# A change to a kernel

A Trainium2 kernel in raw Bass. Each change is traced through the code before it is run; then its result is given, and at the end why.

## The inputs

The reference program's inputs, by name, type and shape:

~~~text
L0_attn_hidden_states: float32 [32, 256, 128]
L0_attn_rel_pos: float32 [1]
L0_attn_Wq: float32 [128, 128]
L0_attn_Wk: float32 [128, 128]
L0_attn_Wv: float32 [128, 128]
L0_attn_Wo: float32 [128, 128]
L0_ffn_w_router: float32 [16, 128]
L0_ffn_gate_up_proj: float32 [16, 128, 512]
L0_ffn_down_proj: float32 [16, 256, 128]
L0_ffn_w_gate: float32 [256, 128]
L0_ffn_w_up: float32 [256, 128]
L0_ffn_w_down: float32 [128, 256]
L1_attn_Wq: float32 [128, 128]
L1_attn_bq: float32 [128]
L1_attn_Wk: float32 [128, 128]
L1_attn_bk: float32 [128]
L1_attn_Wv: float32 [128, 128]
L1_attn_bv: float32 [128]
L1_attn_Wo: float32 [128, 128]
L1_attn_bo: float32 [128]
L1_ffn_attention_mask: float32 [4, 1, 512, 512]
L1_ffn_position_ids: int32 [4, 512]
L1_ffn_router_w: float32 [128, 1]
L1_ffn_router_b: float32 [1]
L1_ffn_wq: float32 [128, 128]
L1_ffn_wk: float32 [128, 128]
L1_ffn_wv: float32 [128, 128]
L1_ffn_wo: float32 [128, 128]
L1_ffn_w1: float32 [128, 512]
L1_ffn_w2: float32 [512, 128]
L1_ffn_ln1: float32 [128]
L1_ffn_ln2: float32 [128]
~~~

## The kernel

This version passes the check below. Parts that the changes do not touch are left out, as marked.

~~~python
from contextlib import ExitStack
import numpy as np
import concourse.bass as bass
from concourse import mybir
F32 = mybir.dt.float32
BF16 = mybir.dt.bfloat16
I32 = mybir.dt.int32
U32 = mybir.dt.uint32
ALU = mybir.AluOpType
ACT = mybir.ActivationFunctionType
AX = mybir.AxisListType
P = 128
B, S, D = 32, 256, 128
TPS = S // P
NT = B * TPS
# ... lines 16 to 23 stand in the diff
NX = NT + NE
def after(engine, sem, count):
    if isinstance(count, int) and count <= 0:
        return
    engine.wait_ge(sem, count)
def after_apart(engine, sem, count, always):
    engine.wait_ge(*always)
    after(engine, sem, count)
def pipeline(engine, steps, n, first):
    def written(it):
        for step, lag in steps:
            if 0 <= it - lag < n:
                step(it - lag, (it - lag) % 2, (it - lag) // 2)
    for it in range(first):
        written(it)
    with engine.Fori(first // 2, n // 2) as k:
        for turn in range(2):
            for step, lag in steps:
                c = turn - lag
                step(k * 2 + c, c % 2, k + c // 2)
    for it in range(n, n + 1 + max(lag for _, lag in steps)):
        written(it)
FIRST = 8
X_PARTS = (1, 4, 8, B)
class Memory:
# ... lines 49 to 57 left out
    def sbuf(self, name, shape, dtype=F32):
        return self.ctx.enter_context(self.nc.sbuf_tensor(name, shape, dtype))
    def psum(self, name, shape, dtype=F32):
        return self.ctx.enter_context(self.nc.psum_tensor(name, shape, dtype))
    def sem(self, name):
        self.sems.append(self.nc.alloc_semaphore(name))
        return self.sems[-1]
def retention_phase(nc, w, keep):
    with Memory(nc) as m:
        x_sb, h2_all, h2T_all, logits_all = keep["x"], keep["h2"], keep["h2T"], keep["logits"]
        ident = keep["ident"]
# ... lines 69 to 116 stand in the diff
        qk_done = m.sem("r_qk_done")
        kv_done = m.sem("r_kv_done")
        qT_copied = m.sem("r_qT_copied")
# ... lines 120 to 127 stand in the diff
        score_done = m.sem("r_score_done")
        oT_sum = m.sem("r_oT_sum")
        oT_copied = m.sem("r_oT_copied")
        y_done = m.sem("r_y_done")
        x1_done = m.sem("r_x1_done")
        stats2_part = m.sem("r_stats2_part")
# ... lines 134 to 139 stand in the diff
        h2T_copied = m.sem("r_h2T_copied")
        h2T_kept = m.sem("r_h2T_kept")
        logits_sum = m.sem("r_logits_sum")
        logits_kept = m.sem("r_logits_kept")
# ... lines 144 to 151 stand in the diff
            for part, end in enumerate(X_PARTS):
# ... lines 153 to 192 stand in the diff
                    pool.wait_ge(prepared, PREPARED)
                nc.gpsimd.tensor_copy(h2_all[:, bass.ds(s * TPS, TPS), :], h2[:, p]).then_inc(h2_kept, 1)
            def keep_h2T(s, p, r):
# ... lines 196 to 205 stand in the diff
                if isinstance(s, int) and s < FIRST:
                    for part, end in enumerate(X_PARTS):
                        if s == (X_PARTS[part - 1] if part else 0) or s == FIRST - 1 and end > FIRST:
                            dve.wait_ge(x_loaded[part], 16)
# ... lines 210 to 300 stand in the diff
                after(act, logits_sum, s - 1)
                nc.scalar.copy(h2T[:, p], ps_tail[:, 0:S]).then_inc(h2T_copied, 1)
            def copy_logits(s, p, r):
# ... lines 304 to 328 stand in the diff
                ins.then_inc(kv_done, 1)
# ... lines 330 to 387 stand in the diff
    gap = i[None, :] - i[:, None]
    decay = np.where(gap >= 0, gamma[:, None, None] ** np.maximum(gap, 0), 0.0).transpose(1, 0, 2)
# ... lines 390 to 400 stand in the diff
    padded = np.zeros((groups, P // RPAD, RPAD, D), wo.dtype)
    padded[:, :, :size] = wo.reshape(groups, P // RPAD, size, D)
    return np.ascontiguousarray(padded.reshape(groups, P, D).transpose(1, 0, 2))
EB = EF // P
PAIR = 2
GATHER_SIZES = (2, 2, 2, 4, 4, 4, 4, 6, 6, 6, 6, 6, 6, 6)
GATHERS = [range(sum(GATHER_SIZES[:n]), sum(GATHER_SIZES[:n + 1])) for n in range(len(GATHER_SIZES))]
assert sum(GATHER_SIZES) == NT
def gather_tiles(nc, keep, n):
    for t in GATHERS[n]:
        nc.gpsimd.indirect_dma_start(keep["h2"][:, t, :], None, keep["sorted_out"],
                                     bass.IndirectOffsetOnAxis(ap=keep["slot"][:, t:t + 1], axis=0)
                                     ).then_inc(keep["gathered"][n], 16)
def mixture_phase(nc, w, keep):
    with Memory(nc) as m:
        x_sb, h2_all, h2T_all, logits = keep["x"], keep["h2"], keep["h2T"], keep["logits"]
        ident, w_up = keep["ident"], keep["expert_up"]
        sorted_in, sorted_out = keep["sorted_in"], keep["sorted_out"]
        before = m.sbuf("m_before", [P, P])
# ... lines 420 to 426 left out
        score = m.sbuf("m_score", [P, NT])
# ... lines 428 to 435 left out
        tiles = m.sbuf("m_tiles", [P, NE])
# ... lines 437 to 451 left out
        bank = [banks[:, i] for i in range(8)]
        loaded = m.sem("m_loaded")
# ... lines 454 to 460 left out
        score_done = m.sem("m_score_done")
# ... lines 462 to 481 left out
        LOADS = 5
        block = m.ctx.enter_context(nc.Block())
        @block.sync
        def _(sp):
            for to, name in ((before, "before"), (rank, "rank"), (tile_no, "tile_no"), (shared_up, "shared_up"),
                             (shared_down, "shared_down")):
                sp.dma_start(to[:], w[name]).then_inc(loaded, 16)
            sp.dma_start(w_down[:], w["ed"]).then_inc(down_loaded, 16)
            for name, to in keep["late"].items():
                sp.dma_start(to[:], w[name]).then_inc(late_loaded, 16)
# ... lines 492 to 505 left out
            sp.wait_ge(loaded, 16 * LOADS)
# ... lines 507 to 524 left out
        def _(dve):
# ... lines 526 to 534 left out
            dve.wait_ge(loaded, 16 * LOADS)
# ... lines 536 to 565 left out
            dve.wait_ge(score_done, 1)
            def scale(s, p, r):
                some = h2_all[:, bass.ds(s * TPS, TPS), :]
                nc.vector.tensor_tensor(some, some, score[:, bass.ds(s * TPS, TPS)].unsqueeze(2)
                                        .to_broadcast([P, TPS, D]), ALU.mult).then_inc(scaled, 1)
# ... lines 571 to 580 left out
            def gated(s, p, r):
                after(dve, gate_done, s + 1)
                after(dve, down_done, s - 1)
                nc.vector.tensor_tensor(hidden[:, p], gate[:, p], bank[2 + p].rearrange("p (f s) -> p f s", f=EB),
                                        ALU.mult).then_inc(hidden_done, 1)
            def add_shared(s, p, r):
                after(dve, down_done, s + 1)
                some = x_sb[:, bass.ds(s * TPS, TPS), :]
                nc.vector.tensor_tensor(some, some, bank[4 + p][:, 0:S].rearrange("p (t d) -> p t d", t=TPS),
                                        ALU.add).then_inc(shared_added, 1)
# ... lines 591 to 627 left out
        def _(pe):
# ... lines 629 to 665 left out
            def read_experts(use):
                def step(t, p, r):
                    _, experts[use] = nc.values_load_multi_w_load_instructions(
                        expert_i[0:1, bass.ds(t * PAIR, PAIR)], engines=[mybir.EngineType.PE], min_val=0, max_val=NE - 1)
# ... lines 670 to 701 left out
AH, AD = 16, D // 16
HALVES = 2
HH = AH // HALVES
PARTS = 3
# ... lines 706 to 708 left out
UNIT = 4
M_UNITS = AH // UNIT * TPS
PT_RING = 4
APAD = 32
AG = AH // 4
# ... lines 714 to 726 left out
def after_most(engine, sem, count, most):
    after(engine, sem, min(count, most) if isinstance(count, int) else count)
def attention_phase(nc, w, keep, out):
    with Memory(nc) as m:
        x_sb, given = keep["x"], keep["h2"]
        ident = keep["ident"]
        gathered = keep["gathered"]
        late = keep["late"]
        wq, wk, wv, wo = late["a_wq"], late["a_wk"], late["a_wv"], late["a_wo"]
        bq, bk, bv, bo, router = late["a_bq"], late["a_bk"], late["a_bv"], late["a_bo"], late["d_rw"]
        bq_scaled = m.sbuf("a_bq_scaled", [P, 1])
        ident_b = m.sbuf("a_ident_b", [P, P], BF16)
        zeros = m.sbuf("a_zeros", [P, 1])
# ... lines 740 to 743 left out
        mv = m.sbuf("a_mv", [P, 2, TPS, 2])
        ve = m.sbuf("a_ve", [P, TPS])
        rstd = m.sbuf("a_rstd", [P, 2, TPS])
        minus_mean = m.sbuf("a_minus_mean", [P, TPS])
        shift = m.sbuf("a_shift", [P, 2, TPS])
        h = m.sbuf("a_h", [P, 2, TPS, D])
        hT = m.sbuf("a_hT", [P, 2, S])
        qk = m.sbuf("a_qk", [P, 2, 2, S])
        rest = m.sbuf("a_rest", [P, 2, S])
        part = m.sbuf("a_part", [P, 2, 2, PARTS, S], BF16)
# ... lines 754 to 758 left out
        v_pad = m.sbuf("a_v_pad", [P, 2, TPS, AH, APAD])
# ... lines 760 to 767 left out
        oT = m.sbuf("a_oT", [P, 2, S])
# ... lines 769 to 787 left out
        stats_done = m.sem("a_stats_done")
        ve_done = m.sem("a_ve_done")
        rstd_done = m.sem("a_rstd_done")
        shift_done = m.sem("a_shift_done")
        h_done = m.sem("a_h_done")
        hT_done = m.sem("a_hT_done")
        hT_copied = m.sem("a_hT_copied")
        qk_done = m.sem("a_qk_done")
        qk_copied = m.sem("a_qk_copied")
        v_done = m.sem("a_v_done")
        v_copied = m.sem("a_v_copied")
# ... lines 799 to 818 left out
        oT_copied = m.sem("a_oT_copied")
# ... lines 820 to 837 left out
        def _(sp):
# ... lines 839 to 842 left out
            def store_parts(s, p, r):
                after(sp, part_step, 8 * (s + 1))
                for half in range(HALVES):
                    after(sp, filled[p][half], twice(8 * FILLS, r))
                    rows = slice(half * HH * AD, (half + 1) * HH * AD)
                    sp.dma_start(part_dram[p, half].rearrange("w a r s -> r (w a) s"),
                                 part[rows, p].rearrange("r w a s -> r (w a) s")).then_inc(part_stored[p][half], 16)
            def fill(half):
                def step(s, p, r):
                    after(sp, part_stored[p][half], 16 * (r + 1))
                    after(sp, e_filled, ((s - 2) * 4 + 2 * half + 2) * (M_UNITS // 8) * 2)
                    for a in range(PARTS):
                        sp.dma_start(q_stack[a * PARTS * AD:(a + 1) * PARTS * AD, p, half],
                                     part_dram[p, half, 0, a].rearrange("(d h) s -> d (h s)", d=AD).unsqueeze(0)
                                     .to_broadcast([PARTS, AD, HH * S])).then_inc(filled[p][half], 16)
                    sp.dma_start(k_stack[0:QK_ROWS, p, half],
                                 part_dram[p, half, 1].rearrange("b (d h) s -> (b d) (h s)", d=AD).unsqueeze(0)
                                 .to_broadcast([PARTS, PARTS * AD, HH * S])).then_inc(filled[p][half], 16)
                return step
            def store_max(half):
                def step(s, p, r):
                    after(sp, maxT_copied, HALVES * s + half + 1)
                    after(sp, max_in[p][half], 16 * r)
                    sp.dma_start(max_dram[p, half].rearrange("(c s) -> c s", s=S), max_T[:, half]
                                 ).then_inc(max_stored[p][half], 16)
                return step
            def fill_max(half):
                def step(s, p, r):
                    after(sp, max_stored[p][half], 16 * (r + 1))
                    sp.dma_start(q_stack[QK_ROWS:EXP_ROWS, p, half],
                                 max_dram[p, half].rearrange("(a n) -> a n", a=PARTS)).then_inc(max_in[p][half], 16)
# ... lines 874 to 922 left out
            def inv_std(s, p, r):
                inv_std_of(s, p, stats_done, mv, ve, minus_mean, ve_done, rstd, rstd_done, shift, shift_done, h_done)
# ... lines 925 to 941 left out
                def step(s, p, r):
                    after(pool, m_read, M_UNITS * s + (half + 1) * M_UNITS // 2)
                    after(pool, maxT_done, HALVES * (s - 1) + half + 1)
                    split(max_step, 8 * s + 4 * half, neg_max[:, p, half], max_rest[:], max_part[:, half, :, 0],
                          max_part[:, half, :, 1], max_part[:, half, :, 2], [P, TPS, HH])
# ... lines 947 to 989 left out
                def step(s, p, r):
                    after(dve, m_filled, M_UNITS * s + j + 1)
                    if j % 4 == 0:
                        after(dve, max_step, 8 * (s - 2) + 4 * half + 4)
                    nc.vector.tensor_reduce(neg_max[:, p, half, t, g * UNIT:(g + 1) * UNIT], slots[SLOT_OF["m", j]][:],
                                            AX.X, ALU.max, negate=True).then_inc(m_read, 1)
                return step
            def normalise(t):
                def step(s, p, r):
                    after(dve, otok_done, TPS * s + t + 1)
                    o = ps_misc[:].rearrange("p (h e) -> p h e", h=AH)
                    nc.vector.reciprocal(inv_sum[:, t], o[:, :, AD]).then_inc(inv_done, 1)
                    after(dve, inv_done, TPS * s + t + 1)
                    if t == 0:
                        after(dve, oT_done, s - 1)
                    nc.vector.tensor_tensor(o_tok[:, p, t], o[:, :, 0:AD],
                                            inv_sum[:, t].unsqueeze(2).to_broadcast([P, AH, AD]), ALU.mult
                                            ).then_inc(otok_copied, 1)
# ... lines 1008 to 1044 left out
            def norm(s, p, r):
                after(act, shift_done, s + 1)
                after(act, hT_done, s - 1)
                for t in range(TPS):
                    ins = nc.scalar.activation(h[:, p, t], x_sb[:, s * TPS + t, :], ACT.Identity,
                                               bias=shift[:, p, t:t + 1], scale=rstd[:, p, t:t + 1])
                ins.then_inc(h_done, 1)
# ... lines 1052 to 1057 left out
                def step(s, p, r):
                    after(act, maxT_done, HALVES * s + half + 1)
                    after(act, max_stored[1 - p][half], 16 * (r + p))
                    nc.scalar.copy(max_T[:, half], ps_misc[:].bitcast(BF16)[0:PARTS * HH, 0:S]).then_inc(maxT_copied, 1)
                return step
            def exponential(j):
                def step(s, p, r):
                    after(act, e_filled, M_UNITS * s + j + 1)
                    after(act, o_done, AG * s + j // 2 - 1)
                    nc.scalar.activation(pT[:, j % PT_RING], slots[SLOT_OF["e", j]][:], ACT.Exp).then_inc(e_read, 1)
                return step
            def copy_o(half):
                def step(s, p, r):
                    after(act, o_done, AG * s + 2 * half + 2)
                    after(act, otok_done, TPS * s)
                    nc.scalar.copy(oT_pad[:, 2 * half:2 * half + 2], ps_o[:]).then_inc(o_copied, 1)
# ... lines 1074 to 1103 left out
                def step(s, p, r):
                    if j % 4 == 0:
                        after(pe, filled[p][half], 16 * FILLS * (r + 1))
                    free_slot("m", j, s)
                    for q in range(UNIT):
                        head = g * UNIT + q
                        ins = nc.tensor.matmul(slots[SLOT_OF["m", j]][:, q],
                                               q_stack[0:QK_ROWS, p, half, head, t * P:(t + 1) * P],
                                               k_stack[0:QK_ROWS, p, half, head], start=True, stop=True)
                    ins.then_inc(m_filled, 1)
# ... lines 1114 to 1163 left out
                def step(s, p, r):
                    after(pe, max_step, 8 * s + 4 * half + 4)
                    misc_free(f"max{half}", s)
                    for t in range(TPS):
                        ins = nc.tensor.transpose(ps_misc[:].bitcast(BF16)[0:PARTS * HH, t * P:(t + 1) * P],
                                                  max_part[:, half, t].rearrange("p a h -> p (a h)"), ident_b[:])
                    ins.then_inc(maxT_done, 1)
                return step
            def by_token(t):
                def step(s, p, r):
                    if t == 0:
                        after(pe, o_copied, HALVES * (s + 1))
                    misc_free(f"token{t}", s)
                    for g in range(AG):
                        ins = nc.tensor.transpose(ps_misc[:, g * P:(g + 1) * P], oT_pad[:, g, t * P:(t + 1) * P],
                                                  ident[:])
                    ins.then_inc(otok_done, 1)
# ... lines 1181 to 1232 left out
def routed_phase(nc, w, keep, out):
    with Memory(nc) as m:
        work, w_tok = keep["h2"], keep["w_tok"]
        ident = keep["ident"]
# ... lines 1237 to 1248 left out
        rows = m.sbuf("d_rows", [P, G], I32)
# ... lines 1250 to 1274 left out
        rstd = m.sbuf("d_rstd", [P, G])
# ... lines 1276 to 1279 left out
        v_pad = m.sbuf("d_v_pad", [P, G, AH, APAD])
        qT = m.sbuf("d_qT", [P, G, P])
        kT = m.sbuf("d_kT", [P, G, P])
# ... lines 1283 to 1286 left out
        oT = m.sbuf("d_oT", [P, 2, AG, P])
        ps = m.psum("d_ps", [P, G, 512])
        loaded = m.sem("d_loaded")
# ... lines 1290 to 1306 left out
        rstd_done = m.sem("d_rstd_done")
# ... lines 1308 to 1311 left out
        v_copied = m.sem("d_v_copied")
# ... lines 1313 to 1317 left out
        score_done = m.sem("d_score_done")
# ... lines 1319 to 1327 left out
        oT_copied = m.sem("d_oT_copied")
        y_done = m.sem("d_y_done")
        x1_done = m.sem("d_x1_done")
# ... lines 1331 to 1393 left out
        def _(dve):
# ... lines 1395 to 1482 left out
            for half, gs in enumerate(halves):
                dve.wait_ge(score_done, (half + 1) * HG)
# ... lines 1485 to 1510 left out
            v.tensor_tensor(x1[:], h_sel[:], ps[:, :, 0:D], ALU.add).then_inc(x1_done, 1)
            dve.wait_ge(x1_done, 1)
# ... lines 1513 to 1515 left out
            dve.wait_ge(rstd_done, 3)
            v.tensor_tensor(square[:], x1[:], by_token(rstd), ALU.mult).then_inc(xn_done, 1)
            for gs in halves:
# ... lines 1519 to 1521 left out
                v.tensor_tensor(square[:, gs], xn[:, gs], x_sel[:, gs], ALU.add).then_inc(result_done, 1)
        @block.scalar
        def _(act):
            for g in range(G):
                act.wait_ge(xnT_done, g + 1)
                nc.scalar.activation(xnT[:, g], ps[:, g, 0:P], ACT.Copy, scale=t["d_ln1"][:]).then_inc(xnT_copied, 1)
            act.wait_ge(preset, 4)
            for g in range(G):
                act.wait_ge(qkv_done, g + 1)
                nc.scalar.copy(v_pad[:, g, :, 0:AD], ps[:, g, 2 * D:3 * D].rearrange("p (h e) -> p h e", h=AH)
                               ).then_inc(v_copied, 1)
# ... lines 1533 to 1537 left out
            for g in range(G):
                act.wait_ge(qkT_done, g + 1)
                nc.scalar.mul(qT[:, g], ps[:, g, 0:P], AD ** -0.5)
                nc.scalar.copy(kT[:, g], ps[:, g, P:2 * P]).then_inc(qkT_copied, 1)
            for g in range(G):
                act.wait_ge(maskT_done, g + 1)
                nc.scalar.copy(mask_T[:, g].rearrange("p c i -> p (c i)"), ps[:, g, 0:S]).then_inc(maskT_copied, 1)
            for g in range(G):
                act.wait_ge(mask_done, g + 1)
                nc.scalar.copy(mask[:, g], ps[:, g, 0:SEL]).then_inc(mask_read, 1)
# ... lines 1548 to 1551 left out
            for g in range(G):
                act.wait_ge(oT_done, g + 1)
                after(act, y_done, g - 1)
                nc.scalar.copy(oT[:, g % 2].rearrange("p a i -> p (a i)"), ps[:, g]).then_inc(oT_copied, 1)
            for g in range(G):
                act.wait_ge(xnT_done, G + g + 1)
                nc.scalar.activation(xnT[:, g], ps[:, g, 0:P], ACT.Copy, scale=t["d_ln2"][:]).then_inc(xnT_copied, 1)
# ... lines 1559 to 1564 left out
        def _(pe):
# ... lines 1566 to 1582 left out
            def transpose_xn(n, xn):
                pe.wait_ge(xn_done, n + 1)
                for g in range(G):
                    nc.tensor.transpose(ps[:, g, 0:P], xn[:, g], ident[:]).then_inc(xnT_done, 1)
# ... lines 1587 to 1611 left out
            for g in range(G):
# ... lines 1613 to 1617 left out
                ins.then_inc(score_done, 1)
            def transpose_and_output(g):
                pe.wait_ge(oT_copied, g + 1)
# ... lines 1621 to 1633 left out
            pe.wait_ge(x1_done, 1)
            transpose_xn(1, square)
            pe.wait_ge(loaded, 2 * 16)
# ... lines 1637 to 1647 left out
def constants4():
# ... lines 1649 to 1651 left out
    return {"d_own_head": f(p[:, None] // AD == np.arange(AH)), "d_row": f(b * S), "d_row_ids": f(np.minimum(b, IDS - 1) * S),
            "d_pick": f(np.arange(B)[:, None, None] == g[None, None, :] * GB + np.arange(GB)[None, :, None]),
            "d_real": f((p % SEL != SEL - 1)[:, None]), "d_column": f(p[:, None] + P * np.arange(TPS)),
            "d_inv": f(np.broadcast_to(1.0 / np.float32(10000.0) ** (np.arange(0, AD, 2, dtype=np.float32) / AD),
                                       (P, AD // 2)))}
def two_layers(nc, w, out):
    with Memory(nc) as m:
        internal = lambda name, rows: nc.dram_tensor(name, (rows, D), F32, kind="Internal").ap()
        keep = {"x": m.sbuf("x", [P, NT, D]), "h2": m.sbuf("h2", [P, NT, D]), "ident": m.sbuf("ident", [P, P]),
# ... lines 1661 to 1670 left out
def layouts(inputs):
    a0 = {k[8:]: v for k, v in inputs.items() if k.startswith("L0_attn_")}
    f0 = {k[7:]: v for k, v in inputs.items() if k.startswith("L0_ffn_")}
    a1 = {k[8:]: v for k, v in inputs.items() if k.startswith("L1_attn_")}
    f1 = {k[7:]: v for k, v in inputs.items() if k.startswith("L1_ffn_")}
# ... lines 1676 to 1682 stand in the diff
         "shared_down": f0["w_down"].T.reshape(EB, P, D).transpose(1, 0, 2),
         "a_wq": by_half(a1["Wq"].T), "a_wk": by_half(a1["Wk"].T), "a_wv": a1["Wv"].T, "a_wo": a1["Wo"].T,
         "a_bq": by_half(a1["bq"][None]).T, "a_bk": by_half(a1["bk"][None]).T,
         "a_bv": on_all(a1["bv"]).T, "a_bo": on_all(a1["bo"]),
         "d_rw": on_all(f1["router_w"][:, 0]), "d_rb": on_all(f1["router_b"]),
         "d_wqkv": np.concatenate([f1["wq"], f1["wk"], f1["wv"]], 1), "d_wo": pad_heads(f1["wo"], AD),
# ... lines 1689 to 1692 left out
    return {name: np.ascontiguousarray(a) for name, a in w.items()}
def kernel(**inputs):
# ... lines 1695 to 1698 left out
    for name, a in layouts({k: np.asarray(v) for k, v in inputs.items()}).items():
# ... lines 1700 to 1705 left out
~~~

## The check

Each version is built for the chip and then run in the instruction-level simulator with its race detector on. The run must end, and the outputs must be finite and agree with the reference within bounds. A version can fail by a data race, a semaphore race, a deadlock, NaN or inf, wrong values, a read of memory that it has not written, or a refusal by the build. The simulator fills memory that was never written with NaN and refuses most reads of bytes that still belong to an earlier tile.

## Change 1, to the kernel above

~~~diff
--- before.py
+++ after.py
@@ -16,8 +16,8 @@
 LN_EPS = 1e-5
 RH, RD = 8, D // 8
 RPAD = 32
-RG = RH * RPAD // P
-RQ = P // RPAD
+RT = P // RPAD
+PAR = RPAD // RD
 NE = 16
 EF = 256
 ZERO_DMA = 1024
@@ -69,48 +69,54 @@
         wq = m.sbuf("r_wq", [P, D])
         wk = m.sbuf("r_wk", [P, D])
         wv = m.sbuf("r_wv", [P, D])
-        wo = m.sbuf("r_wo", [P, RG, D])
+        wo = m.sbuf("r_wo", [P, D])
         router = m.sbuf("r_router", [P, NE])
         decay = m.sbuf("r_decay", [P, RH, P])
         q_decay = m.sbuf("r_q_decay", [P, P])
+        q_scale = m.sbuf("r_q_scale", [P, PAR])
         k_decay = m.sbuf("r_k_decay", [P, D])
-        own_head = m.sbuf("r_own_head", [P, RH, RPAD])
+        own_head = m.sbuf("r_own_head", [P, D])
         half = m.sbuf("r_half", [P, TPS])
         eps = m.sbuf("r_eps", [P, TPS])
+        zeros = m.sbuf("r_zeros", [P, TPS])
         stats = m.sbuf("r_stats", [P, 2, 2, TPS, 6])
         mv1 = m.sbuf("r_mv1", [P, 2, TPS, 2])
         mv2 = m.sbuf("r_mv2", [P, 2, TPS, 2])
         ve1 = m.sbuf("r_ve1", [P, TPS])
         ve2 = m.sbuf("r_ve2", [P, TPS])
+        minus_mean1 = m.sbuf("r_minus_mean1", [P, TPS])
+        minus_mean2 = m.sbuf("r_minus_mean2", [P, TPS])
         rstd1 = m.sbuf("r_rstd1", [P, 2, TPS])
         rstd2 = m.sbuf("r_rstd2", [P, 2, TPS])
+        shift1 = m.sbuf("r_shift1", [P, 2, TPS])
+        shift2 = m.sbuf("r_shift2", [P, 2, TPS])
         h = m.sbuf("r_h", [P, 2, TPS, D])
         hT = m.sbuf("r_hT", [P, 2, S])
-        qT = m.sbuf("r_qT", [P, 2, S])
+        qT = m.sbuf("r_qT", [P, 2, PAR, S])
         kT = m.sbuf("r_kT", [P, 2, S])
-        q_spread = m.sbuf("r_q_spread", [P, 2, RH, S])
-        v_pad = m.sbuf("r_v_pad", [P, 2, TPS, RH, RPAD])
+        v_pad = m.sbuf("r_v_pad", [P, 2, TPS, RT, PAR * PAR, RD])
         k_tok = m.sbuf("r_k_tok", [P, 2, D])
+        q_sum = m.sbuf("r_q_sum", [P, P])
         q_late = m.sbuf("r_q_late", [P, 2, P])
-        state = m.sbuf("r_state", [P, 2, RH, RPAD])
-        score = m.sbuf("r_score", [P, 2, TPS * RG, RQ, P])
-        oT = m.sbuf("r_oT", [P, 2, RG, S])
+        state = m.sbuf("r_state", [P, 2, D])
+        score = m.sbuf("r_score", [P, 2, RT, TPS, PAR, P])
+        oT = m.sbuf("r_oT", [P, 2, S])
         h2 = m.sbuf("r_h2", [P, 2, TPS, D])
         h2T = m.sbuf("r_h2T", [P, 2, S])
-        ps_hT = m.psum("ps_hT", [P, S])
+        ps_score = [m.psum(f"ps_score{j}", [P, TPS, PAR, P]) for j in range(RT)]
         ps_qk = m.psum("ps_qk", [P, 2, S])
-        ps_kv = m.psum("ps_kv", [P, 3, D])
-        ps_score = [m.psum(f"ps_score{i}", [P, RQ, P]) for i in range(2)]
-        ps_state = m.psum("ps_state", [P, RH * RPAD])
-        ps_oT = m.psum("ps_oT", [P, RG, S])
+        ps_kv = m.psum("ps_kv", [P, 4, D])
+        ps_turns = m.psum("ps_turns", [P, 2, S])
         ps_tail = m.psum("ps_tail", [P, 512])
         loaded = m.sem("r_loaded")
+        loaded_late = m.sem("r_loaded_late")
         x_loaded = [m.sem(f"r_x_loaded{i}") for i in range(len(X_PARTS))]
         zeroed = m.sem("r_zeroed")
         stats1_part = m.sem("r_stats1_part")
         stats1_done = m.sem("r_stats1_done")
         ve1_done = m.sem("r_ve1_done")
         rstd1_done = m.sem("r_rstd1_done")
+        shift1_done = m.sem("r_shift1_done")
         h_done = m.sem("r_h_done")
         hT_done = m.sem("r_hT_done")
         hT_copied = m.sem("r_hT_copied")
@@ -120,8 +126,8 @@
         kT_copied = m.sem("r_kT_copied")
         v_copied = m.sem("r_v_copied")
         k_tok_done = m.sem("r_k_tok_done")
+        q_sum_done = m.sem("r_q_sum_done")
         q_late_done = m.sem("r_q_late_done")
-        q_spread_done = [m.sem(f"r_q_spread_done{i}") for i in range(2)]
         state_sum = m.sem("r_state_sum")
         state_done = m.sem("r_state_done")
         score_sum = m.sem("r_score_sum")
@@ -134,6 +140,7 @@
         stats2_done = m.sem("r_stats2_done")
         ve2_done = m.sem("r_ve2_done")
         rstd2_done = m.sem("r_rstd2_done")
+        shift2_done = m.sem("r_shift2_done")
         h2_done = m.sem("r_h2_done")
         h2_kept = m.sem("r_h2_kept")
         h2T_done = m.sem("r_h2T_done")
@@ -144,8 +151,10 @@
         zero_rows = h2_all[:].rearrange("p t d -> p (t d)")[:, NT * D - ZERO_DMA:]
         PREPARED = 16 * (1 + NX * D // ZERO_DMA)
         prepared = m.sem("r_prepared")
-        LOADS = 10
-        UNITS = TPS * RG
+        FIRST_LOADS = ((ident, "ident"), (wq, "r_wq"), (wk, "r_wk"), (wv, "r_wv"), (q_scale, "q_scale"), (k_decay, "k_decay"))
+        LATE_LOADS = ((decay, "decay"), (own_head, "own_head"), (q_decay, "q_decay"), (wo, "r_wo"), (router, "router"))
+        LOADED, LOADED_LATE = 16 * len(FIRST_LOADS), 16 * len(LATE_LOADS)
+        v_own = lambda p, tiles: v_pad[:, p, tiles, :, 0:PAR * PAR:PAR * PAR - 1]
         block = m.ctx.enter_context(nc.Block())
         @block.sync
         def _(sp):
@@ -153,40 +162,37 @@
                 tiles = slice(TPS * X_PARTS[part - 1] if part else 0, TPS * end)
                 sp.dma_start(x_sb[:, tiles], w["x"][:, tiles]).then_inc(x_loaded[part], 16)
                 if part == 0:
-                    for to, name in ((wq, "r_wq"), (wk, "r_wk"), (wv, "r_wv"), (ident, "ident"), (k_decay, "k_decay"),
-                                     (q_decay, "q_decay"), (decay, "decay"), (own_head, "own_head"), (wo, "r_wo"),
-                                     (router, "router")):
+                    for to, name in FIRST_LOADS:
                         sp.dma_start(to[:], w[name]).then_inc(loaded, 16)
-            sp.wait_ge(zeroed, 5)
-            def spread_q(s, p, r):
-                after(sp, qT_copied, s + 1)
-                after(sp, score_sum, UNITS * (s - 1))
-                for head in range(RH):
-                    rows = slice(head * RD, (head + 1) * RD)
-                    sp.dma_start(q_spread[rows, p, head, :], qT[rows, p, :]).then_inc(q_spread_done[p], 16)
-            pipeline(sp, [(spread_q, 3)], B, FIRST)
-            sp.wait_ge(loaded, 16 * LOADS)
-            for done in q_spread_done:
-                sp.wait_ge(done, 16 * RH * B // 2)
+                if part == 1:
+                    for to, name in LATE_LOADS:
+                        sp.dma_start(to[:], w[name]).then_inc(loaded_late, 16)
+            sp.wait_ge(loaded, LOADED)
+            sp.wait_ge(loaded_late, LOADED_LATE)
         @block.gpsimd
         def _(pool):
-            nc.gpsimd.memset(zero_rows, 0.0).then_inc(zeroed, 1)
             nc.gpsimd.memset(half[:], -0.5).then_inc(zeroed, 1)
             nc.gpsimd.memset(eps[:], LN_EPS).then_inc(zeroed, 1)
-            nc.gpsimd.memset(v_pad[:], 0.0).then_inc(zeroed, 1)
-            nc.gpsimd.memset(q_spread[:], 0.0).then_inc(zeroed, 1)
-            pool.wait_ge(zeroed, 5)
-            def inv_std(s, p, mv, stats_done, ve, ve_done, rstd, done, used):
+            nc.gpsimd.memset(zeros[:], 0.0).then_inc(zeroed, 1)
+            pool.wait_ge(zeroed, 3)
+            def inv_std(s, p, mv, stats_done, ve, minus_mean, ve_done, rstd, rstd_done, shift, shift_done, used):
                 after(pool, stats_done, s + 1)
-                after(pool, done, s)
+                after(pool, rstd_done, s)
                 nc.gpsimd.tensor_tensor(ve[:], mv[:, p, :, 1], eps[:], ALU.add).then_inc(ve_done, 1)
-                after(pool, ve_done, s + 1)
+                after(pool, shift_done, s)
+                nc.gpsimd.tensor_tensor(minus_mean[:], zeros[:], mv[:, p, :, 0], ALU.subtract).then_inc(ve_done, 1)
+                after(pool, ve_done, 2 * (s + 1))
                 after(pool, used, s - 1)
-                nc.gpsimd.tensor_tensor(rstd[:, p], ve[:], half[:], ALU.pow).then_inc(done, 1)
+                nc.gpsimd.tensor_tensor(rstd[:, p], ve[:], half[:], ALU.pow).then_inc(rstd_done, 1)
+                after(pool, rstd_done, s + 1)
+                nc.gpsimd.tensor_tensor(shift[:, p], minus_mean[:], rstd[:, p], ALU.mult).then_inc(shift_done, 1)
             def inv_std1(s, p, r):
-                inv_std(s, p, mv1, stats1_done, ve1, ve1_done, rstd1, rstd1_done, h_done)
+                inv_std(s, p, mv1, stats1_done, ve1, minus_mean1, ve1_done, rstd1, rstd1_done, shift1, shift1_done, h_done)
+                if isinstance(s, int) and s == 0:
+                    nc.gpsimd.memset(v_pad[:], 0.0).then_inc(zeroed, 1)
+                    nc.gpsimd.memset(zero_rows, 0.0).then_inc(zeroed, 1)
             def inv_std2(s, p, r):
-                inv_std(s, p, mv2, stats2_done, ve2, ve2_done, rstd2, rstd2_done, h2_done)
+                inv_std(s, p, mv2, stats2_done, ve2, minus_mean2, ve2_done, rstd2, rstd2_done, shift2, shift2_done, h2_done)
             def keep_h2(s, p, r):
                 after(pool, h2_done, s + 1)
                 if isinstance(s, int) and s == B - ZERO_DMA // (TPS * D):
@@ -196,10 +202,15 @@
                 after(pool, h2T_copied, s + 1)
                 nc.gpsimd.tensor_copy(h2T_all[:, bass.ds(s * S, S)], h2T[:, p]).then_inc(h2T_kept, 1)
             def decay_q(s, p, r):
+                if isinstance(s, int) and s == 0:
+                    pool.wait_ge(loaded_late, LOADED_LATE)
                 after(pool, qT_copied, s + 1)
+                after(pool, q_late_done, s)
+                nc.gpsimd.tensor_tensor(q_sum[:], qT[:, p, 0, P:], qT[:, p, 1, P:], ALU.add).then_inc(q_sum_done, 1)
+                after(pool, q_sum_done, s + 1)
                 after(pool, oT_sum, s - 1)
-                nc.gpsimd.tensor_tensor(q_late[:, p], qT[:, p, P:], q_decay[:], ALU.mult).then_inc(q_late_done, 1)
-            pipeline(pool, [(keep_h2T, 6), (decay_q, 4), (inv_std1, 1), (inv_std2, 5), (keep_h2, 6)], B, FIRST)
+                nc.gpsimd.tensor_tensor(q_late[:, p], q_sum[:], q_decay[:], ALU.mult).then_inc(q_late_done, 1)
+            pipeline(pool, [(keep_h2, 6), (decay_q, 3), (inv_std1, 0), (keep_h2T, 6), (inv_std2, 4)], B, FIRST)
         @block.vector
         def _(dve):
             def stats1_of(s, p, r):
@@ -210,91 +221,96 @@
                 for t in range(TPS):
                     nc.vector.bn_stats(stats[:, 0, p, t], x_sb[:, s * TPS + t, :]).then_inc(stats1_part, 1)
             def settle1(s, p, r):
+                after(dve, shift1_done, s - 1)
                 after(dve, stats1_part, TPS * (s + 1))
             def moments1(s, p, r):
                 for t in range(TPS):
                     ins = nc.vector.bn_aggr(mv1[:, p, t], stats[:, 0, p, t])
                 ins.then_inc(stats1_done, 1)
-            def norm1(s, p, r):
-                after(dve, rstd1_done, s + 1)
-                after(dve, hT_done, s - 1)
-                for t in range(TPS):
-                    ins = nc.vector.tensor_scalar(h[:, p, t], x_sb[:, s * TPS + t, :], mv1[:, p, t, 0:1],
-                                                  rstd1[:, p, t:t + 1], ALU.subtract, ALU.mult)
-                ins.then_inc(h_done, 1)
-            def decayed(s, p, r):
+            def decayed_k(s, p, r):
                 if isinstance(s, int) and s == 0:
-                    dve.wait_ge(loaded, 16 * LOADS)
+                    dve.wait_ge(loaded, LOADED)
                 after(dve, kv_done, s + 1)
-                after(dve, v_copied, s + 1)
                 after(dve, state_sum, s - 1)
                 nc.vector.tensor_tensor(k_tok[:, p], ps_kv[:, 0], k_decay[:], ALU.mult).then_inc(k_tok_done, 1)
             def mask_state(s, p, r):
                 after(dve, state_sum, s + 1)
                 after(dve, oT_sum, s - 1)
-                nc.vector.tensor_tensor(state[:, p], ps_state[:].rearrange("p (h e) -> p h e", h=RH), own_head[:],
-                                        ALU.mult).then_inc(state_done, 1)
-            def decay_scores(s, p, r):
-                after(dve, oT_sum, s - 1)
-                for u in range(UNITS):
-                    after(dve, score_sum, UNITS * s + u + 1)
-                    g = u % RG
-                    nc.vector.tensor_tensor(score[:, p, u], ps_score[u % 2][:], decay[:, g * RQ:(g + 1) * RQ],
-                                            ALU.mult).then_inc(score_done, 1)
+                nc.vector.tensor_tensor(state[:, p], ps_kv[:, 3], own_head[:], ALU.mult).then_inc(state_done, 1)
+            def decay_scores(tile):
+                def step(s, p, r):
+                    if isinstance(s, int) and s == 0 and tile == 0:
+                        dve.wait_ge(loaded_late, LOADED_LATE)
+                    after(dve, score_sum, RT * s + tile + 1)
+                    if tile == 0:
+                        after(dve, oT_sum, s - 1)
+                    own = decay[:, tile * PAR:(tile + 1) * PAR].unsqueeze(1).to_broadcast([P, TPS, PAR, P])
+                    nc.vector.tensor_tensor(score[:, p, tile], ps_score[tile][:], own, ALU.mult).then_inc(score_done, 1)
+                return step
             def residual(s, p, r):
                 after(dve, y_done, s + 1)
                 tiles = x_sb[:, bass.ds(s * TPS, TPS), :]
                 nc.vector.tensor_tensor(tiles, tiles, ps_tail[:, 0:S].rearrange("p (t d) -> p t d", t=TPS),
                                         ALU.add).then_inc(x1_done, 1)
             def stats2_of(s, p, r):
-                after_apart(dve, x1_done, s + 1, (loaded, 16 * LOADS))
+                after_apart(dve, x1_done, s + 1, (loaded, LOADED))
                 for t in range(TPS):
                     nc.vector.bn_stats(stats[:, 1, p, t], x_sb[:, s * TPS + t, :]).then_inc(stats2_part, 1)
             def settle2(s, p, r):
+                after(dve, shift2_done, s - 1)
                 after(dve, stats2_part, TPS * (s + 1))
             def moments2(s, p, r):
                 for t in range(TPS):
                     ins = nc.vector.bn_aggr(mv2[:, p, t], stats[:, 1, p, t])
                 ins.then_inc(stats2_done, 1)
-            def norm2(s, p, r):
-                after(dve, rstd2_done, s + 1)
-                after(dve, h2T_done, s - 1)
-                after(dve, h2_kept, s - 1)
-                for t in range(TPS):
-                    ins = nc.vector.tensor_scalar(h2[:, p, t], x_sb[:, s * TPS + t, :], mv2[:, p, t, 0:1],
-                                                  rstd2[:, p, t:t + 1], ALU.subtract, ALU.mult)
-                ins.then_inc(h2_done, 1)
-            pipeline(dve, [(decayed, 3), (mask_state, 4), (decay_scores, 4), (residual, 5), (stats2_of, 5),
-                           (stats1_of, 0), (settle2, 5), (settle1, 0), (norm1, 1), (moments2, 5), (moments1, 0),
-                           (norm2, 5)], B, FIRST)
+            D_ = [(decay_scores(tile), 3) for tile in range(RT)]
+            pipeline(dve, [D_[0], D_[1], (mask_state, 3), D_[2], (stats1_of, 0), D_[3], (settle1, 0), (residual, 4),
+                           (moments1, 0), (stats2_of, 4), (settle2, 4), (decayed_k, 2), (moments2, 4)], B, FIRST)
         @block.scalar
         def _(act):
-            act.wait_ge(zeroed, 4)
             def prepare(s, p, r):
                 if isinstance(s, int) and s == FIRST - 2:
                     nc.scalar.dma_start(keep["expert_up"][:], w["eu"]).then_inc(prepared, 16)
                     sorted_rows = keep["sorted_in"].rearrange("(p r) d -> p (r d)", p=P)
                     for at in range(0, NX * D, ZERO_DMA):
                         nc.scalar.dma_start(sorted_rows[:, at:at + ZERO_DMA], zero_rows).then_inc(prepared, 16)
+            def norm(s, p, h, rstd, shift, done):
+                for t in range(TPS):
+                    ins = nc.scalar.activation(h[:, p, t], x_sb[:, s * TPS + t, :], ACT.Identity,
+                                               bias=shift[:, p, t:t + 1], scale=rstd[:, p, t:t + 1])
+                ins.then_inc(done, 1)
+            def norm1(s, p, r):
+                after(act, shift1_done, s + 1)
+                after(act, hT_done, s - 1)
+                norm(s, p, h, rstd1, shift1, h_done)
+            def norm2(s, p, r):
+                after(act, shift2_done, s + 1)
+                after(act, h2T_done, s - 1)
+                after(act, h2_kept, s - 1)
+                norm(s, p, h2, rstd2, shift2, h2_done)
             def copy_qkv(s, p, r):
+                if isinstance(s, int) and s == 0:
+                    act.wait_ge(loaded, LOADED)
+                    act.wait_ge(zeroed, 5)
                 after(act, qk_done, s + 1)
-                after(act, q_spread_done[p], 16 * RH * r)
                 after(act, q_late_done, s - 1)
-                nc.scalar.mul(qT[:, p], ps_qk[:, 0], RD ** -0.5).then_inc(qT_copied, 1)
-                after(act, score_sum, UNITS * (s - 1))
+                after(act, score_sum, RT * (s - 1))
                 nc.scalar.copy(kT[:, p], ps_qk[:, 1]).then_inc(kT_copied, 1)
+                for u in range(PAR):
+                    ins = nc.scalar.activation(qT[:, p, u], ps_qk[:, 0], ACT.Copy, scale=q_scale[:, u:u + 1])
+                ins.then_inc(qT_copied, 1)
                 after(act, kv_done, s + 1)
                 after(act, oT_sum, s - 1)
-                nc.scalar.copy(v_pad[:, p, :, :, 0:RD],
-                               ps_kv[:, 1:3].rearrange("p t (h e) -> p t h e", h=RH)).then_inc(v_copied, 1)
+                nc.scalar.copy(v_own(p, slice(0, TPS)).rearrange("p t j a e -> p (t j) a e"),
+                               ps_kv[:, 1:3].rearrange("p t (j a e) -> p (t j) a e", j=RT, a=PAR)).then_inc(v_copied, 1)
             def copy_oT(s, p, r):
                 after(act, oT_sum, s + 1)
                 after(act, y_done, s - 1)
-                nc.scalar.copy(oT[:, p], ps_oT[:]).then_inc(oT_copied, 1)
+                nc.scalar.copy(oT[:, p], ps_turns[:, 1]).then_inc(oT_copied, 1)
             def copy_hT(s, p, r):
                 after(act, hT_done, s + 1)
                 after(act, kv_done, s - 1)
-                nc.scalar.copy(hT[:, p], ps_hT[:]).then_inc(hT_copied, 1)
+                nc.scalar.copy(hT[:, p], ps_turns[:, 0]).then_inc(hT_copied, 1)
             def copy_h2T(s, p, r):
                 after(act, h2T_done, s + 1)
                 after(act, h2T_kept, s - 1)
@@ -304,25 +320,26 @@
                 after(act, logits_sum, s + 1)
                 nc.scalar.copy(logits_all[:, bass.ds(s * TPS, TPS), :],
                                ps_tail[:, 0:TPS * NE].rearrange("p (t e) -> p t e", t=TPS)).then_inc(logits_kept, 1)
-            pipeline(act, [(copy_qkv, 3), (prepare, 0), (copy_h2T, 6), (copy_oT, 5), (copy_logits, 6), (copy_hT, 2)], B, FIRST)
+            pipeline(act, [(norm1, 1), (copy_oT, 4), (copy_h2T, 6), (norm2, 5), (copy_hT, 1), (copy_qkv, 2),
+                           (copy_logits, 6), (prepare, 0)], B, FIRST)
             act.wait_ge(prepared, PREPARED)
         @block.tensor
         def _(pe):
-            pe.wait_ge(loaded, 16 * LOADS)
+            pe.wait_ge(loaded, LOADED)
             def transpose_h(s, p, r):
                 after(pe, h_done, s + 1)
                 after(pe, hT_copied, s)
-                for t in range(TPS):
-                    ins = nc.tensor.transpose(ps_hT[:, t * P:(t + 1) * P], h[:, p, t], ident[:])
+                after(pe, oT_copied, s - 2)
+                for t in range(TPS):
+                    ins = nc.tensor.transpose(ps_turns[:, 0, t * P:(t + 1) * P], h[:, p, t], ident[:])
                 ins.then_inc(hT_done, 1)
             def project(s, p, r):
                 after(pe, hT_copied, s + 1)
                 after(pe, qT_copied, s)
-                after(pe, kT_copied, s)
-                nc.tensor.matmul(ps_qk[:, 0], wq[:], hT[:, p], start=True, stop=True)
-                nc.tensor.matmul(ps_qk[:, 1], wk[:], hT[:, p], start=True, stop=True).then_inc(qk_done, 1)
-                after(pe, k_tok_done, s)
+                nc.tensor.matmul(ps_qk[:, 1], wk[:], hT[:, p], start=True, stop=True)
+                nc.tensor.matmul(ps_qk[:, 0], wq[:], hT[:, p], start=True, stop=True).then_inc(qk_done, 1)
                 after(pe, v_copied, s)
+                after(pe, state_done, s)
                 nc.tensor.matmul(ps_kv[:, 0], hT[:, p, 0:P], wk[:], start=True, stop=True)
                 for t in range(TPS):
                     ins = nc.tensor.matmul(ps_kv[:, 1 + t], hT[:, p, t * P:(t + 1) * P], wv[:], start=True, stop=True)
@@ -330,58 +347,59 @@
             def sum_state(s, p, r):
                 after(pe, k_tok_done, s + 1)
                 after(pe, v_copied, s + 1)
-                after(pe, state_done, s)
-                nc.tensor.matmul(ps_state[:], k_tok[:, p], v_pad[:, p, 0], start=True, stop=True).then_inc(state_sum, 1)
-            def scores(units):
-                def step(s, p, r):
-                    after(pe, kT_copied, s + 1)
-                    after(pe, q_spread_done[p], 16 * RH * (r + 1))
-                    for u in units:
-                        c, g = u // RG, u % RG
-                        after(pe, score_done, UNITS * s + u - 1)
-                        nc.tensor.matmul(ps_score[u % 2][:], kT[:, p, c * P:(c + 1) * P],
-                                         q_spread[:, p, g * RQ:(g + 1) * RQ, c * P:(c + 1) * P],
-                                         start=True, stop=True).then_inc(score_sum, 1)
-                return step
+                nc.tensor.matmul(ps_kv[:, 3], k_tok[:, p], v_own(p, 0), start=True, stop=True).then_inc(state_sum, 1)
+            def scores(s, p, r):
+                after(pe, kT_copied, s + 1)
+                after(pe, qT_copied, s + 1)
+                after(pe, score_done, RT * s)
+                for c in range(TPS):
+                    for tile in range(RT):
+                        rows = slice(tile * RPAD, (tile + 1) * RPAD)
+                        ins = nc.tensor.matmul(ps_score[tile][:, c], kT[rows, p, c * P:(c + 1) * P],
+                                               qT[rows, p, :, c * P:(c + 1) * P], start=True, stop=True)
+                        if c == TPS - 1:
+                            ins.then_inc(score_sum, 1)
             def sum_values(s, p, r):
                 after(pe, q_late_done, s + 1)
                 after(pe, state_done, s + 1)
-                after(pe, score_done, UNITS * (s + 1))
+                after(pe, score_done, RT * (s + 1))
                 after(pe, oT_copied, s)
-                last = P * (TPS - 1)
-                for g in range(RG):
-                    nc.tensor.matmul(ps_oT[:, g, last:], state[:, p, g * RQ:(g + 1) * RQ], q_late[:, p],
-                                     start=g == 0, stop=False, skip_group_check=True)
+                after_most(pe, hT_copied, s + 3, B)
+                nc.tensor.matmul(ps_turns[:, 1, P:], state[:, p], q_late[:, p], start=True, stop=False,
+                                 skip_group_check=True)
                 for c in range(TPS):
-                    for g in range(RG):
-                        for q in range(RQ):
-                            rows = slice(q * RPAD, (q + 1) * RPAD)
-                            ins = nc.tensor.matmul(ps_oT[rows, g, c * P:(c + 1) * P], v_pad[:, p, c, g * RQ + q],
-                                                   score[:, p, c * RG + g, q], start=False,
-                                                   stop=c == TPS - 1 and g == RG - 1, skip_group_check=True)
+                    for a in range(PAR):
+                        for tile in range(RT):
+                            rows = slice(tile * RPAD, (tile + 1) * RPAD)
+                            ins = nc.tensor.matmul(ps_turns[rows, 1, c * P:(c + 1) * P],
+                                                   v_pad[:, p, c, tile, a * PAR:(a + 1) * PAR],
+                                                   score[:, p, tile, c, a], start=False,
+                                                   stop=c == TPS - 1 and a == PAR - 1, skip_group_check=True)
                 ins.then_inc(oT_sum, 1)
             def output(s, p, r):
                 after(pe, oT_copied, s + 1)
-                after(pe, logits_kept, s)
-                for t in range(TPS):
-                    for g in range(RG):
-                        ins = nc.tensor.matmul(ps_tail[:, t * D:(t + 1) * D], oT[:, p, g, t * P:(t + 1) * P], wo[:, g],
-                                               start=g == 0, stop=g == RG - 1)
+                after(pe, h2T_copied, s - 1)
+                after(pe, logits_kept, s - 2)
+                for t in range(TPS):
+                    ins = nc.tensor.matmul(ps_tail[:, t * D:(t + 1) * D], oT[:, p, t * P:(t + 1) * P], wo[:],
+                                           start=True, stop=True)
                 ins.then_inc(y_done, 1)
             def transpose_h2(s, p, r):
                 after(pe, h2_done, s + 1)
-                after(pe, x1_done, s + 1)
+                after_most(pe, x1_done, s + 2, B)
+                after(pe, logits_kept, s)
                 for t in range(TPS):
                     ins = nc.tensor.transpose(ps_tail[:, t * P:(t + 1) * P], h2[:, p, t], ident[:])
                 ins.then_inc(h2T_done, 1)
             def route(s, p, r):
                 after(pe, h2T_copied, s + 1)
+                after_most(pe, x1_done, s + 3, B)
                 for t in range(TPS):
                     ins = nc.tensor.matmul(ps_tail[:, t * NE:(t + 1) * NE], h2T[:, p, t * P:(t + 1) * P], router[:],
                                            start=True, stop=True)
                 ins.then_inc(logits_sum, 1)
-            pipeline(pe, [(sum_state, 4), (transpose_h2, 6), (scores((0, 1)), 4), (route, 6), (scores((2, 3)), 4),
-                           (output, 5), (project, 2), (sum_values, 4), (transpose_h, 1)], B, FIRST)
+            pipeline(pe, [(sum_values, 4), (transpose_h2, 6), (scores, 3), (sum_state, 3), (transpose_h, 1), (output, 4),
+                           (project, 2), (route, 6)], B, FIRST)
 def constants():
     gamma = (1.0 - np.exp2(-5.0 - np.arange(RH))).astype(np.float32).astype(np.float64)
     i = np.arange(P)
@@ -390,11 +408,10 @@
     head = np.arange(D) // RD
     q_decay = gamma[head][:, None] ** (i[None, :] + 1)
     k_decay = gamma[head][None, :] ** (P - 1 - i[:, None])
-    own = np.zeros((P, RH, RPAD))
-    for c in range(D):
-        own[c, head[c], :RD] = 1.0
+    own = head[:, None] == head[None, :]
+    q_scale = (head[:, None] % PAR == np.arange(PAR)[None, :]) * RD ** -0.5
     f = lambda a: np.ascontiguousarray(a, dtype=np.float32)
-    return {"decay": f(decay), "q_decay": f(q_decay), "k_decay": f(k_decay), "own_head": f(own),
+    return {"decay": f(decay), "q_decay": f(q_decay), "k_decay": f(k_decay), "own_head": f(own), "q_scale": f(q_scale),
             "ident": f(np.eye(P))}
 def pad_heads(wo, size):
     groups = D // size * RPAD // P
@@ -1676,7 +1693,7 @@
     on_all = lambda v: np.broadcast_to(v[None], (P,) + v.shape)
     w = {**constants(), **constants2(), **constants4(),
          "x": a0["hidden_states"].reshape(NT, P, D).transpose(1, 0, 2),
-         "r_wq": a0["Wq"], "r_wk": a0["Wk"], "r_wv": a0["Wv"], "r_wo": pad_heads(a0["Wo"], RD),
+         "r_wq": a0["Wq"], "r_wk": a0["Wk"], "r_wv": a0["Wv"], "r_wo": a0["Wo"],
          "router": f0["w_router"].T, "eu": f0["gate_up_proj"].transpose(1, 0, 2),
          "ed": f0["down_proj"].reshape(NE, EB, P, D).transpose(2, 0, 1, 3),
          "shared_up": np.stack([f0["w_gate"].T, f0["w_up"].T], 1).reshape(P, 2, EB, P),
~~~

### Trace

1. Hunks, in order.
 - Constants: RT = 4 and PAR = 2 replace RG and RQ.
 - Buffers: `wo` unpadded; new `q_scale`, `zeros`, `minus_mean*`, `shift*`, `q_sum`; `qT` gains a PAR axis; `q_spread` goes; `v_pad`, `state`, `score`, `oT` reshaped.
 - PSUM: four `ps_score`, `ps_qk`, `ps_kv` (now 4 slots, the state included), `ps_turns` (hT and oT), `ps_tail`.
 - Semaphores: `loaded_late`, `shift1_done`, `shift2_done`, `q_sum_done` added; `q_spread_done` removed.
 - SP: loads split, spread DMAs removed.
 - Pool: shift computed, two memsets moved, `decay_q` in two steps.
 - DVE: norms removed, `decayed` becomes `decayed_k`, score decay per tile.
 - ACT: norms added, qT copied twice.
 - PE: all steps revised, lags changed.
 - Host: `own_head`, `q_scale`, `r_wo`.

2. PSUM space. `ps_score[j]` is 2·2·128·4 = 2048 bytes, four banks. `ps_qk`, `ps_kv` (4·128·4), `ps_turns` and `ps_tail` are 2048 bytes each. The total is exactly 8 banks. SBUF loses `q_spread` (16 KiB per partition) and gains less.

3. Arithmetic. `0:PAR*PAR:PAR*PAR-1` selects cells 0 and 3. For a=0, cells 0,1 hold (v of head 2j, zero); for a=1, cells 2,3 hold (zero, v of head 2j+1). The 32 output rows come out in natural head order, which the unpadded `wo` needs. `q_scale` keeps heads of parity u; `q_sum` adds both halves back. These are right.

4. Late loads. Does PE read `wo` or `router` without waiting on `loaded_late`? `sum_values(0)` needs `q_late_done`, and Pool executed `pool.wait_ge(loaded_late, LOADED_LATE)` before it; `output` and `route` come later. `mask_state(0)` follows D_[0], which waits for `own_head`. `q_scale` is under `act.wait_ge(loaded, LOADED)`, 96 = 6·16. All covered.

5. Zeroing. Three memsets give `zeroed` 3; `v_pad` and `zero_rows` raise it to 5 after `inv_std1(0)`. ACT waits for 5 in `copy_qkv(0)` at it=2, before `v_pad` is written and before `prepare` at it=6. `keep_h2(28)` falls in the epilogue at it=34, where s is an int and waits on `prepared`.

6. `ps_turns` holds two tenants. `sum_values(s)` runs at it=s+4 after transposes up to s+2, and waits `hT_copied` s+3, capped at B. `transpose_h(s)` follows `sum_values(s-3)` and waits `oT_copied` s-2. Both match exactly. The start=True matmul clears the bank's bits, and the start=False matmuls then overwrite at a=0 and add at a=1; no transpose falls inside the step. The Trainium skill's PSUM page makes zero regions per bank and quadrant, so this group is sound.

7. `ps_tail`. `transpose_h2(s)` follows `output(s+1)` and `route(s-1)`: waits x1 s+2 and logits s. `route(s)` follows `output(s+2)`: x1 s+3. `output(s)` follows `transpose_h2(s-2)` and `route(s-3)`: h2T s-1, logits s-2. Each tenant has one reader, finished before the next write.

8. Row tiles. `scores` uses 32-row operands at partitions 0, 32, 64, 96, each writing its own bank, so no two row tiles share one. `score_sum` rises once per tile after c=1, and PE completes matmuls in program order. `after(pe, score_done, RT * s)` frees all four banks.

9. Pool and norm reuse. `ve_done` reaches 2(s+1) after both operations. `rstd[:, p]` is rewritten only after `h_done` s-1. `settle1` waits `shift1_done` s-1, so mv1 of s-2 has been read. At s=2, does `stats1_of` overwrite stats that `moments1(0)` still reads? Both are on VectorE, and `settle1(1)` has waited for `stats1_part` 4, raised by `stats1_of(1)` behind `moments1(0)`, so the earlier reads are complete; no stale read arises.

10. Deadlock, trip it=12. PE `sum_values(8)` needs only results of trip 11. `transpose_h(11)` needs ACT's `norm1(11)`, fed by Pool trip 11, and `oT_copied` 9, fed by the `sum_values(8)` just issued. `project(10)` needs `state_done` 10 from `mask_state(9)`, fed by this trip's `sum_state(9)`. `route(6)` needs x1 9, from `residual(8)` after `output(8)`. No cycle. In the last trips the `after_most` caps stop waits beyond B.

11. `ps_kv` bank. PE writers: `project(s)` waits `v_copied` s and `state_done` s; the latter implies k_tok of s-1. `sum_state(s)` waits `k_tok_done` and `v_copied` s+1. So PE is ordered against both readers. `mask_state(s)` reads slot 3 after `sum_state(s)`, hence after the v copy, and the next v write waits for it.

12. What orders the two readers of slots 0 to 2? DVE `decayed_k(s)` waits `kv_done` s+1 and `state_sum` s-1, then reads `ps_kv[:, 0]`. ACT `copy_qkv(s)` waits `kv_done` s+1 and `oT_sum` s-1, then reads `ps_kv[:, 1:3]`. The removed line in `decayed` was `after(dve, v_copied, s + 1)`; it was what put the DVE read after the ACT read.

13. Could another wait order them? At s=0 both older counts are ≤ 0, so both are released by `kv_done` 1. At s=10, `state_sum` 9 and `oT_sum` 9 concern older tiles. ACT waits on nothing from `decayed_k(s)` before its v copy, and DVE on nothing from that copy. Both read all 128 partitions of one 2 KiB bank. The Trainium skill's PSUM page says ScalarE-read against VectorE-read on one bank and quadrant raises the collision, disjoint columns included. ACT usually starts later, behind kT and two qT copies, but that is timing and not order.

14. Weighing. Deadlock, values, loads and the other bank hand-overs close. The `ps_kv` reader pair lost its only ordering, on every tile from s=0. The forecast is a PSUM bank conflict between `decayed_k` and the v copy in `copy_qkv`; the remaining doubt is whether two reads of disjoint columns are reported.

Verdict before the run: it fails with a data race (chance of passing: 35 in 100).

### Result

The version failed with a data race.

~~~text
PsumBankConflict: PSUM bank conflict (core 0): Activation READ(ps_kv) and the earlier DVE READ(ps_kv) both use PSUM bank 5, partitions 0-31, and nothing orders them: the earlier instruction is DVE instruction #13 and engine Activation is only synchronized with DVE instructions through #8.
Prior Instruction I-451 : DVE TensorTensor wait:S[r_kv_done]>=1 out=[dt.float32@r_k_tok_set:[[256, 128], [1, 128]]] in=[dt.float32@ps_kv_set:[[512, 128], [1, 128]], dt.float32@r_k_decay_set:[[128, 128], [1, 128]]] op=AluOpType.mult  update:S[r_k_tok_done]++1
Current Instruction I-867 : ACT TensorCopy wait:S[r_kv_done]>=1 out=[dt.float32@r_v_pad_set:[[1024, 128], [64, 8], [48, 2], [1, 16]]] in=[dt.float32@ps_kv_set+128:[[512, 128], [1, 256]]]  update:S[r_v_copied]++1
~~~

## Trying a fix

Steps 12 and 13 found this: DVE instruction #13 is `decayed_k(0)`, the Activation read at `ps_kv_set+128` the v copy, both released by `r_kv_done` at 1. Restoring the removed `v_copied` wait orders them; both results already gate `sum_state`. No other printed reader pair shares this slip.

~~~diff
--- before.py
+++ after.py
@@ -232,4 +232,5 @@
                     dve.wait_ge(loaded, LOADED)
                 after(dve, kv_done, s + 1)
+                after(dve, v_copied, s + 1)
                 after(dve, state_sum, s - 1)
                 nc.vector.tensor_tensor(k_tok[:, p], ps_kv[:, 0], k_decay[:], ALU.mult).then_inc(k_tok_done, 1)
~~~

Each `decayed_k(s)` now follows the v copy of the same tile; the next v copy already waits through `project` and `state_done`. The copy needs nothing from this or a later `decayed_k`: `project(s)` needs only `mask_state(s-1)`, earlier in DVE's trip, so no cycle closes. `v_copied` rises only on ACT, so its count stays ordered. A fault hidden behind this early stop is the main doubt. Chance of passing: 84 in 100.

The patched version passed the check.

The pass confirms that restoring `v_copied` orders the two reads; the patched version was not run on a chip. The fault is cured. DVE's k multiply can no longer overlap ACT's v copy; a `k_tok_done` wait before that copy would order the pair the other way. "needs only `mask_state(s-1)`" holds for direct waits on DVE alone: `project` also waits on `hT_copied`, `qT_copied` and `v_copied`, which ACT raises; the first goes back to `moments1(s)`, two DVE trips earlier. The `stats` reuse of step 9 raised no report.

## Why change 1 failed

The deciding rule is in the Trainium skill's PSUM page: two engines may not use one bank and 32-partition quadrant at once, two reads included. Before the change, the wait in `decayed` kept DVE behind ACT's copy. On a chip, overlapping ScalarE and VectorE reads were measured to raise the error and mostly return wrong data; whether these two would overlap in time on silicon is not run.

The trace in hindsight. The forecast was right. Steps 12 and 13 decided it, and they hold.

Step 6 is false where it says "the start=False matmuls then overwrite at a=0 and add at a=1". That holds for c = 0 only. For c = 1 the `start=True` matmul already wrote `ps_turns[:, 1, P:]` and set its bits, so a = 0 adds as well, which the sum needs.

The result settles step 14's doubt: two reads of disjoint columns in one bank and quadrant are reported. The patched version's pass agrees, in the simulator, with the steps that closed the deadlock, value and load questions. No left-out line carried the verdict.

To carry over. When a rewrite drops a wait between two engines that read or write the same PSUM bank and 32-partition quadrant, check what else orders those two accesses. Disjoint columns do not excuse them, and sharing the producer's semaphore does not order them.
